# A change to a kernel

A Trainium2 kernel in Tile. Each change is traced through the code before it is run; then its result is given, and at the end why.

## The inputs

From the reference program:

~~~python
kernel_name = 'mk_perceiver_d2_seqx_r4_3895b4'
~~~

The reference program's inputs, by name, type and shape:

~~~text
x: float32 [64, 32, 256]
ctx_1024: float32 [64, 257, 256]
mask_SxS2_ik1: int32 [32, 257]
L0_xattn_Wq: float32 [256, 256]
L0_xattn_bq: float32 [256]
L0_xattn_Wk: float32 [256, 256]
L0_xattn_bk: float32 [256]
L0_xattn_Wv: float32 [256, 256]
L0_xattn_bv: float32 [256]
L0_attn_ln1_g: float32 [256]
L0_attn_ln1_b: float32 [256]
L0_attn_ln2_g: float32 [256]
L0_attn_ln2_b: float32 [256]
L0_attn_time_decay: float32 [256]
L0_attn_time_first: float32 [256]
L0_attn_tm_k: float32 [1, 1, 256]
L0_attn_tm_v: float32 [1, 1, 256]
L0_attn_tm_r: float32 [1, 1, 256]
L0_attn_Wk: float32 [256, 256]
L0_attn_Wv: float32 [256, 256]
L0_attn_Wr: float32 [256, 256]
L0_attn_Wo: float32 [256, 256]
L0_attn_cm_k: float32 [1, 1, 256]
L0_attn_cm_r: float32 [1, 1, 256]
L0_attn_Wck: float32 [1024, 256]
L0_attn_Wcr: float32 [256, 256]
L0_attn_Wcv: float32 [256, 1024]
L0_ffn_Wg: float32 [256, 8]
L0_ffn_We: float32 [8, 256, 256]
L0_ffn_be: float32 [8, 256]
L1_xattn_wq: float32 [256, 256]
L1_xattn_wk: float32 [128, 256]
L1_xattn_wv: float32 [128, 256]
L1_xattn_wo: float32 [256, 256]
L1_xattn_ln_gamma: float32 [256]
L1_xattn_ln_beta: float32 [256]
L1_attn_in_proj_w: float32 [1024, 256]
L1_attn_in_proj_b: float32 [1024]
L1_attn_conv_w: float32 [512, 1, 4]
L1_attn_conv_b: float32 [512]
L1_attn_x_proj_w: float32 [33, 512]
L1_attn_x_proj_b: float32 [33]
L1_attn_A_log: float32 [512, 16]
L1_attn_D: float32 [512]
L1_attn_out_proj_w: float32 [256, 512]
L1_attn_out_proj_b: float32 [256]
L1_attn_ln_gamma: float32 [256]
L1_attn_ln_beta: float32 [256]
L1_ffn_gate_w: float32 [8, 256]
L1_ffn_gate_b: float32 [8]
L1_ffn_rms_w: float32 [8]
L1_ffn_w1: float32 [8, 256, 512]
L1_ffn_b1: float32 [8, 512]
L1_ffn_w2: float32 [8, 512, 256]
L1_ffn_b2: float32 [8, 256]
~~~

## The kernel

This version passes the check below. Parts that the changes do not touch are left out, as marked.

~~~python
from contextlib import ExitStack
import concourse.bass as bass
import concourse.tile as tile
from concourse import mybir
from concourse.masks import make_identity
from concourse._compat import with_exitstack
F32 = mybir.dt.float32
BF16 = mybir.dt.bfloat16
I32 = mybir.dt.int32
AF = mybir.ActivationFunctionType
ALU = mybir.AluOpType
AX = mybir.AxisListType
P = 128
NB, T, S, D = 64, 32, 257, 256
NTOK = NB * T
NT = NTOK // P
NBLK = 4
BT = NTOK // NBLK
NEG = -1.0e9
BIG = -1.0e38
MAGIC = 12582912.0
LN_EPS = 1e-5
RMS_EPS = 1e-6
F32_EPS = 1.1920928955078125e-07
_CHAN = [
# ... lines 26 to 32 left out
    ("L1_ffn_b1", 32),
]
CHAN_AT, _n = {}, 0
for _name, _k in _CHAN:
    CHAN_AT[_name] = _n
    _n += _k
NCHAN = _n
class Ctx:
    def after(self, later, earlier):
        self.tc.add_manual_dep(
            later.ins, earlier.ins.name,
            mybir.DependencyInfo(mybir.DependencyClass.NoSync, mybir.DependencyReason.DATA), reason="order",
        )
def _consts(k):
    nc, c = k.nc, k.const
    k.ident = c.tile([P, P], F32, name="ident", tag="ident")
    make_identity(nc, k.ident)
    k.identb = c.tile([P, P], BF16, name="identb", tag="identb")
    nc.vector.tensor_copy(k.identb, k.ident)
    k.ones = c.tile([P, P], F32, name="ones", tag="ones")
    nc.gpsimd.memset(k.ones, 1.0)
    k.bmask = c.tile([P, 4], F32, name="bmask", tag="bmask")
    nc.vector.tensor_reduce(k.bmask, k.ident.rearrange("p (j n) -> p j n", n=32), AX.X, ALU.add)
    k.chan = c.tile([P, NCHAN], F32, name="chan", tag="chan")
    nc.scalar.dma_start(k.chan, k.i["chan"])
def _chan(k, name, j=0):
    at = CHAN_AT[name] + j
    return k.chan[:, at : at + 1]
def _rsqrt(k, out, in_, scale, eps):
    nc, n, f = k.nc, in_.shape[0], in_.shape[1]
    v = k.small.tile([P, 16], F32, name="rs_v", tag="rs_v")[:n, :f]
    r = k.small.tile([P, 16], F32, name="rs_r", tag="rs_r")[:n, :f]
    t = k.small.tile([P, 16], F32, name="rs_t", tag="rs_t")[:n, :f]
    nc.gpsimd.tensor_scalar(v, in_, scale, eps, ALU.mult, ALU.add)
    nc.scalar.activation(r, v, AF.Ln)
    nc.scalar.activation(r, r, AF.Exp, scale=-0.5)
    nc.gpsimd.tensor_tensor(t, r, r, ALU.mult)
    nc.gpsimd.tensor_tensor(t, t, v, ALU.mult)
    nc.gpsimd.tensor_scalar(t, t, -0.5, 1.5, ALU.mult, ALU.add)
    nc.gpsimd.tensor_tensor(out, r, t, ALU.mult)
def _stats(k, tiles, tag):
    nc = k.nc
    mv = k.small.tile([P, 4, 2], F32, name="mv", tag=f"mv{tag}")
    for j, t in enumerate(tiles):
        st = k.small.tile([P, 6], F32, name="st", tag="st")
        nc.vector.bn_stats(st, t)
        nc.vector.bn_aggr(mv[:, j, :], st)
    rstd = k.small.tile([P, 4], F32, name="rstd", tag=f"rstd{tag}")
    _rsqrt(k, rstd, mv[:, :, 1], 1.0, LN_EPS)
    return mv, rstd
def _norm(k, out, x, mv, rstd, j):
    k.nc.vector.tensor_scalar(out, x, mv[:, j, 0:1], rstd[:, j : j + 1], ALU.subtract, ALU.mult)
def _to_channels(k, tiles, evac, new=None):
    for c in range(2):
        ps = new([P, BT], "tps") if new else k.psa.tile([P, BT], F32, name="tps", tag="a")
        for j, t in enumerate(tiles):
            k.nc.tensor.transpose(ps[:, j * P : (j + 1) * P], t[:, c * P : (c + 1) * P], k.ident)
        evac(c, ps)
def _load_w(k, pool, name, nk, n, eng=None):
    t = pool.tile([P, nk, n], F32, name=f"w_{name}", tag=f"w_{name}")
    (eng or k.nc.sync).dma_start(t, k.i[name].rearrange("(k p) n -> p k n", p=P))
    return t
def stage0(k):
    nc, i = k.nc, k.i
    with ExitStack() as es:
        w = es.enter_context(k.tc.tile_pool(name="w0", bufs=1))
        blk = es.enter_context(k.tc.tile_pool(name="blk0", bufs=2))
        ld = es.enter_context(k.tc.tile_pool(name="ld0", bufs=2))
        wk = es.enter_context(k.tc.tile_pool(name="wk0", bufs=2))
        wq = _load_w(k, w, "L0_xattn_WqT", 2, D)
        wkk = _load_w(k, w, "L0_xattn_Wk", 2, D)
        wv = _load_w(k, w, "L0_xattn_WvT", 2, D)
        bv = w.tile([1, D], F32, name="bv", tag="bv")
        nc.scalar.dma_start(bv, i["L0_xattn_bv"])
        mask = w.tile([P, S], I32, name="mask", tag="mask")
        for j in range(4):
            nc.scalar.dma_start(mask[32 * j : 32 * j + 32, :], i["mask_SxS2_ik1"])
        off = w.tile([P, S], I32, name="off", tag="off")
        nc.vector.tensor_scalar(off, mask, 0.0, None, ALU.is_equal)
        neg = w.tile([P, S], F32, name="neg", tag="neg")
        nc.gpsimd.memset(neg, NEG)
        for b in range(NBLK):
            xs = k.x[4 * b : 4 * b + 4]
            mv, rstd = _stats(k, xs, "0")
            xn = []
            for j in range(4):
                t = wk.tile([P, D], F32, name="xn", tag="xn", bufs=4)
                _norm(k, t, xs[j], mv, rstd, j)
                xn.append(t)
            xnT = blk.tile([P, 2, BT], F32, name="xnT", tag="xnT", bufs=1)
            _to_channels(k, xn, lambda c, ps: nc.scalar.copy(xnT[:, c, :], ps))
            qT = blk.tile([P, 2, BT], F32, name="qT", tag="qT", bufs=1)
            for o in range(2):
                ps = k.psa.tile([P, BT], F32, name="qps", tag="a")
# ... lines 127 to 129 left out
            qk = blk.tile([P, 2, BT], F32, name="qk", tag="qk")
            for d in range(2):
                ps = k.psa.tile([P, BT], F32, name="qkps", tag="a")
# ... lines 133 to 135 left out
            qb = k.small.tile([P, 4], F32, name="qb", tag="qb")
            ps = k.psb.tile([P, 4], F32, name="qbps", tag="b")
# ... lines 138 to 144 left out
            for j in range(4):
                g = 4 * b + j
                cT = ld.tile([P, 2, 4, S], F32, name="cT", tag="cT")
                nc.sync.dma_start(cT, i["ctxT"][g])
                cn = ld.tile([P, 4, 2, D], F32, name="cn", tag="cn")
                for e in range(4):
                    nc.sync.dma_start(cn[:, e], i["ctx"][4 * g + e, 0 : 2 * P, :].rearrange("(m p) d -> p m d", p=P))
                cl = ld.tile([4, D], F32, name="cl", tag="cl")
                nc.sync.dma_start(cl, i["ctx"][4 * g : 4 * g + 4, 2 * P, :])
                _quant_ctx(k, g, cT, cn, cl, wk)
                sc = k.psa.tile([P, S], F32, name="sc", tag="a")
# ... lines 156 to 162 left out
                s = wk.tile([P, S], F32, name="s", tag="s")
                nc.vector.tensor_scalar(s, sc, qb[:, j : j + 1], None, ALU.add)
                nc.vector.copy_predicated(s, off, neg)
                nm = k.small.tile([P, 1], F32, name="nm", tag="nm")
                nc.vector.tensor_reduce(nm, s, AX.X, ALU.max, negate=True)
                sm = k.small.tile([P, 1], F32, name="sm", tag="sm")
                p = wk.tile([P, S], F32, name="p", tag="p")
                nc.scalar.activation(p, s, AF.Exp, bias=nm, accum_out=sm)
                rs = k.small.tile([P, 1], F32, name="rs", tag="rs")
                nc.vector.reciprocal(rs, sm)
                pl = k.small.tile([P, 4], F32, name="pl", tag="pl")
                nc.vector.tensor_scalar(pl, k.bmask, p[:, 2 * P : 2 * P + 1], None, ALU.mult)
                pt_ps = k.psb.tile([P, 3, P], F32, name="pt_ps", tag="b")
# ... lines 176 to 178 left out
                pt = wk.tile([P, 3, P], F32, name="pt", tag="pt")
                nc.scalar.copy(pt[:, 0:2, :], pt_ps[:, 0:2, :])
                nc.scalar.copy(pt[0:4, 2, :], pt_ps[0:4, 2, :])
                av_ps = k.psb.tile([P, D], F32, name="av_ps", tag="b")
# ... lines 183 to 187 left out
                av = wk.tile([P, D], F32, name="av", tag="av")
                nc.scalar.activation(av, av_ps, AF.Copy, scale=rs)
                avT_ps = k.psb.tile([P, 2, P], F32, name="avT_ps", tag="b")
                for c in range(2):
                    nc.tensor.transpose(avT_ps[:, c, :], av[:, c * P : (c + 1) * P], k.ident)
                avT = wk.tile([P, 2, P], F32, name="avT", tag="avT")
                nc.scalar.copy(avT, avT_ps)
                o_ps = k.psb.tile([P, D], F32, name="o_ps", tag="b")
# ... lines 196 to 199 left out
def _quant_ctx(k, g, cT, cn, cl, pool):
    nc = k.nc
    ss = k.small.tile([P, 9], F32, name="ss", tag="q_ss9")
    am = k.small.tile([P, 9], F32, name="am", tag="q_am9")
    nc.gpsimd.memset(ss[:, 8:9], float(D))
    nc.gpsimd.memset(am[:, 8:9], 1.0)
    for t in range(8):
        junk = pool.tile([P, D], F32, name="junk", tag="junk", bufs=1)
        nc.scalar.activation(junk, cn[:, t % 4, t // 4, :], AF.Square, accum_out=ss[:, t : t + 1])
    junk = pool.tile([P, D], F32, name="junk", tag="junk", bufs=1)
    nc.scalar.activation(junk[0:4], cl, AF.Square, accum_out=ss[0:4, 8:9])
    nc.vector.tensor_reduce(am[:, 0:8].rearrange("p (m e) -> p e m", m=2), cn, AX.X, ALU.max, apply_absolute_value=True)
    nc.vector.tensor_reduce(am[0:4, 8:9], cl, AX.X, ALU.max, apply_absolute_value=True)
    rr = k.small.tile([P, 9], F32, name="rr", tag="q_rr9")
    _rsqrt(k, rr, ss, 1.0 / D, RMS_EPS)
    sq = k.small.tile([P, 2, 9], F32, name="sq", tag="q_sq9")
    _steps(k, am, rr, sq[:, 0, :], sq[:, 1, :])
    nc.gpsimd.tensor_copy(k.cdq[:, 8 * g : 8 * g + 8], sq[:, 1, 0:8])
    nc.gpsimd.tensor_copy(k.dql[:, g : g + 1], sq[0:4, 1, 8:9])
    sqT_ps = k.psb.tile([18, P], F32, name="sqT_ps", tag="b")
    nc.tensor.transpose(sqT_ps, sq.rearrange("p a t -> p (a t)"), k.ident)
    sqT = pool.tile([18, P], F32, name="sqT", tag="sqT", bufs=2)
# ... lines 222 to 226 left out
    scb = pool.tile([P, 4, S], F32, name="scb", tag="scb", bufs=2)
    nc.sync.dma_start(scb, k.steps[g, 0].partition_broadcast(P))
    r = pool.tile([P, 2, 4, S], F32, name="r", tag="q_r", bufs=1)
    nc.gpsimd.tensor_tensor(r, cT, scb.unsqueeze(1).to_broadcast([P, 2, 4, S]), ALU.mult)
    cq = pool.tile([P, 2, 4, S], BF16, name="cq", tag="cq", bufs=2)
    nc.vector.tensor_scalar(cq, r, MAGIC, MAGIC, ALU.add, ALU.subtract)
    nc.sync.dma_start(k.cq[g], cq)
def _steps(k, am, rr, sc, dq):
    nc = k.nc
    nc.vector.tensor_tensor(am, am, rr, ALU.mult)
    nc.vector.tensor_scalar(am, am, 1e-5, None, ALU.max)
    nc.vector.tensor_scalar(dq, am, 1.0 / 127.0, None, ALU.mult)
    nc.vector.reciprocal(sc, am)
    nc.vector.tensor_scalar(sc, sc, 127.0, None, ALU.mult)
    nc.vector.tensor_tensor(sc, sc, rr, ALU.mult)
def _quant_rows(k, src, rr, ints, dq):
    nc = k.nc
    am = k.small.tile([P, 4], F32, name="am", tag="q_am")
    nc.vector.tensor_reduce(am, src, AX.X, ALU.max, apply_absolute_value=True)
    sc = k.small.tile([P, 4], F32, name="qsc", tag="q_sc")
    _steps(k, am, rr, sc, dq)
    for t in range(4):
        nc.vector.tensor_scalar(src[:, t, :], src[:, t, :], sc[:, t : t + 1], MAGIC, ALU.mult, ALU.add)
    nc.vector.tensor_scalar(ints, src, MAGIC, 127.0, ALU.subtract, ALU.min)
def _shift_mix(k, pool, hT, names):
    nc = k.nc
    d = pool.tile([P, 2, 16, T], F32, name="d", tag="mix", bufs=4)
# ... lines 254 to 260 left out
    for n in names:
        o = pool.tile([P, 2, 16, T], F32, name="mix", tag="mix", bufs=4)
        for c in range(2):
            nc.vector.scalar_tensor_tensor(o[:, c], d[:, c], _chan(k, n, c), hT[:, c, :, 0:T], ALU.mult, ALU.add)
        outs.append(o.rearrange("p c b t -> p c (b t)"))
    return outs
def stage1(k):
    nc, i = k.nc, k.i
    with ExitStack() as es:
        w = es.enter_context(k.tc.tile_pool(name="w1", bufs=1))
        u = es.enter_context(k.tc.tile_pool(name="u1", bufs=12))
        wk = es.enter_context(k.tc.tile_pool(name="wk1", bufs=1))
# ... lines 273 to 275 left out
        wdec = w.tile([P, 2], F32, name="wdec", tag="wdec")
        at = CHAN_AT["L0_attn_time_decay"]
        nc.scalar.activation(wdec, k.chan[:, at : at + 2], AF.Exp)
        nc.vector.tensor_scalar(wdec, wdec, -1.0, None, ALU.mult)
        at = CHAN_AT["L0_attn_time_first"]
        uw = w.tile([P, 2], F32, name="uw", tag="uw")
        nc.vector.tensor_tensor(uw, wdec, k.chan[:, at : at + 2], ALU.add)
        def padded(name, fill, shape=(16, T + 1)):
            t = w.tile([P, *shape], F32, name=name, tag=name)
            nc.gpsimd.memset(t, fill)
            return t
        wt, kp, e1b, e2b, e2bv = [], [], [], [], []
        for c in range(2):
# ... lines 289 to 295 left out
        def seq(t):
            return t.rearrange("p b t -> p (b t)")
        def new(name):
            return u.tile([P, 16, T], F32, name=name, tag="u")
        def new_p(name):
            return u.tile([P, 16, T + 1], F32, name=name, tag="u")
        def project(wname, xT, o):
            ps = k.psa.tile([P, 16, T], F32, name="prj", tag="a")
            for c in range(2):
                nc.tensor.matmul(
                    ps.rearrange("p b t -> p (b t)"), wT[wname][:, c, o * P : (o + 1) * P], xT[:, c, :],
                    start=c == 0, stop=c == 1,
                )
            return ps
        def norm_to(hT, xs, scales, g, b):
            def evac(c, ps):
                nc.scalar.activation(
                    hT[:, c, :, 1:], ps.rearrange("p (b t) -> p b t", t=T), AF.Identity,
                    bias=_chan(k, b, c), scale=_chan(k, g, c),
                )
            hn = []
            for j in range(4):
                t = wk.tile([P, D], F32, name="hn", tag="hn", bufs=4)
                nc.vector.tensor_scalar(t, xs[j], scales[0][:, j, 0:1], scales[1][:, j : j + 1], ALU.subtract, ALU.mult)
                hn.append(t)
            _to_channels(k, hn, evac)
        for b in range(NBLK):
            xs = k.x[4 * b : 4 * b + 4]
            mv, rstd = _stats(k, xs, "1")
            xn = []
            for j in range(4):
                t = wk.tile([P, D], F32, name="xn", tag="xn", bufs=6)
                nc.gpsimd.tensor_scalar(t, xs[j], mv[:, j, 0:1], rstd[:, j : j + 1], ALU.subtract, ALU.mult)
                xn.append(t)
            r2 = k.small.tile([P, 4], F32, name="r2", tag="r2")
            nc.vector.tensor_tensor(r2, rstd, rstd, ALU.mult)
            nc.vector.tensor_tensor(r2, r2, mv[:, :, 1], ALU.mult)
            _rsqrt(k, r2, r2, 1.0, LN_EPS)
            nc.vector.tensor_tensor(r2, r2, rstd, ALU.mult)
            hT = hTs[0]
            norm_to(hT, xs, (mv, r2), "L0_attn_ln1_g", "L0_attn_ln1_b")
            xk, xv, xr = _shift_mix(k, wk, hT, ["L0_attn_tm_k", "L0_attn_tm_v", "L0_attn_tm_r"])
            rw = wk.tile([P, 2, BT], F32, name="rw", tag="rw", bufs=1)
            for c in range(2):
# ... lines 340 to 351 left out
                for t, op, sign in ((e1bc, ALU.max, -1.0), (e2bc, ALU.min, 1.0)):
                    nc.vector.tensor_scalar(t[:, :, 1:], q, uw[:, c : c + 1], 0.0, ALU.subtract, op)
                    nc.scalar.activation(t[:, :, 1:], t[:, :, 1:], AF.Exp, scale=sign)
                nc.gpsimd.tensor_tensor(e2bvc[:, :, 1:], e2bc[:, :, 1:], v, ALU.mult)
                nc.vector.tensor_scalar(e1, q, 0.0, None, ALU.max)
                nc.vector.tensor_scalar(e2, q, 0.0, None, ALU.min)
                nc.scalar.activation(e1, e1, AF.Exp, scale=-1.0)
                nc.scalar.activation(e2, e2, AF.Exp)
                aa, bb = new_p("aa"), new_p("bb")
# ... lines 361 to 371 left out
            for j in range(4):
                ps = k.psb.tile([P, D], F32, name="wo", tag="b")
# ... lines 374 to 382 left out
            for j in range(4):
                ps = k.psa.tile([P, D], F32, name="cr", tag="a")
                for c in range(2):
                    nc.tensor.matmul(ps, xr[:, c, j * P : (j + 1) * P], wT["cr"][:, c, :], start=c == 0, stop=c == 1)
                sg = wk.tile([P, D], F32, name="sg", tag="sg", bufs=4)
                nc.scalar.activation(sg, ps, AF.Sigmoid)
                sgs.append(sg)
                cvs.append(k.psb.tile([P, D], F32, name="cv", tag="b"))
            def up(h):
                ps = k.psa.tile([P, BT], F32, name="ck", tag="a")
                for c in range(2):
                    nc.tensor.matmul(ps, wck[:, c, h * P : (h + 1) * P], xk[:, c, :], start=c == 0, stop=c == 1)
                kk = wk.tile([P, BT], F32, name="kk", tag="kk", bufs=3)
                nc.scalar.activation(kk, ps, AF.Relu)
                nc.gpsimd.tensor_tensor(kk, kk, kk, ALU.mult)
                return kk
            ahead = [up(0), up(1)]
            for h in range(8):
# ... lines 401 to 408 left out
def stage2(k):
    nc, i = k.nc, k.i
    E = 8
    with ExitStack() as es:
        w = es.enter_context(k.tc.tile_pool(name="w2", bufs=1))
        wk = es.enter_context(k.tc.tile_pool(name="wk2", bufs=2))
        wg = _load_w(k, w, "L0_ffn_Wg", 2, E)
        we = w.tile([P, 2, E, D], F32, name="we", tag="we")
        for c in range(2):
            nc.sync.dma_start(we[:, c], i["L0_ffn_We"][:, c * P : (c + 1) * P, :].rearrange("e p d -> p e d"))
        be = w.tile([E, D], F32, name="be", tag="be")
        nc.scalar.dma_start(be, i["L0_ffn_be"])
        before = w.tile([P, E, E], F32, name="before", tag="before")
# ... lines 422 to 424 left out
        for b in range(NBLK):
            xs = k.x[4 * b : 4 * b + 4]
            mv, rstd = _stats(k, xs, "2")
            xn = []
            for j in range(4):
                t = wk.tile([P, D], F32, name="xn", tag="xn", bufs=8)
                _norm(k, t, xs[j], mv, rstd, j)
                xn.append(t)
            xT = wk.tile([P, 2, BT], F32, name="xT", tag="xT")
            _to_channels(k, xn, lambda c, ps: nc.scalar.copy(xT[:, c, :], ps))
            lg = k.psb.tile([P, 4, E], F32, name="lg", tag="b")
# ... lines 436 to 438 left out
            def rows(name):
                return k.small.tile([P, 4], F32, name=name, tag=name)
            def over(t):
                return t.unsqueeze(2).to_broadcast([P, 4, E])
            mx, sm = rows("mx"), rows("sm")
            pr = wk.tile([P, 4, E], F32, name="pr", tag="pr")
# ... lines 445 to 452 left out
            gt = wk.tile([P, 4, E, E], F32, name="gt", tag="gt")
            eq = wk.tile([P, 4, E, E], F32, name="eq", tag="eq")
# ... lines 455 to 458 left out
            rank = wk.tile([P, 4, E], F32, name="rank", tag="rank")
# ... lines 460 to 465 left out
            gT_ps = k.psb.tile([P, BT], F32, name="gT_ps", tag="b")
            for j in range(4):
                nc.tensor.transpose(gT_ps[0:E, j * P : (j + 1) * P], pr[:, j, :], k.ident)
            gT = wk.tile([E, BT], F32, name="gT", tag="gT")
            nc.scalar.copy(gT, gT_ps[0:E, :])
            for j in range(4):
                r = slice(j * P, (j + 1) * P)
                ps = k.psb.tile([P, D], F32, name="beps", tag="b")
                nc.tensor.matmul(ps, gT[:, r], be, start=True, stop=True)
                nc.vector.tensor_tensor(xs[j], ps, xs[j], ALU.add)
                for e in range(0, E, 2):
                    ps = k.psa.tile([P, 2, D], F32, name="weps", tag="a")
# ... lines 478 to 483 left out
def _weights_quant(k, w, wk):
# ... lines 485 to 487 left out
    for n in ("L1_xattn_wqT", "L1_xattn_wkvT", "L1_xattn_woT"):
        raw[n] = wk.tile([P, 2, D], F32, name=f"raw_{n}", tag=f"raw_{n}", bufs=1)
        nc.sync.dma_start(raw[n], i[n].rearrange("(k p) n -> p k n", p=P))
    sums = wk.tile([P, 4], F32, name="wsums", tag="wsums")
    for j, (_, n, lo, hi) in enumerate(parts):
        nc.vector.tensor_reduce(sums[:, j : j + 1], raw[n][:, :, lo:hi], AX.XY, ALU.add, apply_absolute_value=True)
    tot = k.ps.tile([P, 4], F32, name="wtot", tag="s")
    nc.tensor.matmul(tot, k.ones, sums, start=True, stop=True)
    mw = w.tile([P, 4], F32, name="mw", tag="mw")
    for j, (_, n, lo, hi) in enumerate(parts):
        nc.vector.tensor_scalar(mw[:, j : j + 1], tot[:, j : j + 1], 1.0 / ((hi - lo) * D), 1e-5, ALU.mult, ALU.max)
    sc = wk.tile([P, 4], F32, name="wsc", tag="wsc")
    nc.vector.reciprocal(sc, mw)
    wb = {n: w.tile([P, 2, D], BF16, name=f"b_{n}", tag=f"b_{n}") for n in raw}
    for j, (_, n, lo, hi) in enumerate(parts):
        r = wk.tile([P, 2, D], F32, name="wr", tag="wr")[:, :, 0 : hi - lo]
        nc.vector.tensor_scalar(r, raw[n][:, :, lo:hi], sc[:, j : j + 1], MAGIC, ALU.mult, ALU.add)
        nc.vector.tensor_scalar(r, r, MAGIC, 1.0, ALU.subtract, ALU.min)
        nc.vector.tensor_scalar(wb[n][:, :, lo:hi], r, -1.0, None, ALU.max)
    return wb["L1_xattn_wqT"], wb["L1_xattn_wkvT"], wb["L1_xattn_woT"], mw
def _stage3(k, w, tmp):
    nc, i = k.nc, k.i
    wq, wkv, wo, mw = _weights_quant(k, w, tmp)
    gamma = w.tile([P, D], F32, name="gamma3", tag="gamma3")
    beta = w.tile([P, D], F32, name="beta3", tag="beta3")
    nc.scalar.dma_start(gamma, i["L1_xattn_ln_gamma"].partition_broadcast(P))
    nc.scalar.dma_start(beta, i["L1_xattn_ln_beta"].partition_broadcast(P))
    half = w.tile([P, 2], F32, name="half", tag="half")
    nc.vector.tensor_reduce(half, k.ident.rearrange("p (i l d) -> p l i d", l=2, d=16), AX.XY, ALU.add)
    sel = w.tile([P, T], F32, name="sel", tag="sel")
    nc.vector.tensor_reduce(sel, k.ident.rearrange("p (l n g) -> p n l g", l=2, g=2), AX.XY, ALU.add)
    lgm = w.tile([P, 2, 2], F32, name="lgm", tag="lgm")
    nc.vector.tensor_reduce(lgm, k.ident.rearrange("p (l n g) -> p l g n", l=2, g=2), AX.X, ALU.add)
    diag = w.tile([4, 4, 32], F32, name="diag", tag="diag")
    nc.vector.tensor_copy(diag, k.ident[0:4, 0:4].unsqueeze(2).to_broadcast([4, 4, 32]))
    pick = w.tile([4, 4, 4], F32, name="pick", tag="pick")
    nc.vector.tensor_copy(pick, k.ident[0:4, 0:4].unsqueeze(2).to_broadcast([4, 4, 4]))
    qsc = w.tile([P, 1], F32, name="qsc", tag="qsc")
    nc.vector.tensor_tensor(qsc, mw[:, 0:1], mw[:, 1:2], ALU.mult)
    nc.vector.tensor_scalar(qsc, qsc, 0.25, None, ALU.mult)
    def ps(shape, name, dt=F32):
        return k.ps.tile(shape, dt, name=name, tag="s")
    def block(b):
        xs = k.x[4 * b : 4 * b + 4]
        mv, rstd = _stats(k, xs, "3")
        xn = k.wk3.tile([P, 4, D], F32, name="xn3", tag="xn3", bufs=1)
        for j in range(4):
            _norm(k, xn[:, j, :], xs[j], mv, rstd, j)
        rr = k.small.tile([P, 4], F32, name="rr", tag="q_rr")
        nc.vector.tensor_tensor(rr, rstd, rstd, ALU.mult)
        nc.vector.tensor_tensor(rr, rr, mv[:, :, 1], ALU.mult)
        _rsqrt(k, rr, rr, 1.0, RMS_EPS)
        xq = k.wk3.tile([P, 4, D], BF16, name="xq", tag="xq")
        dq = k.small.tile([P, 4], F32, name="dq", tag="dq")
        _quant_rows(k, xn, rr, xq, dq)
        nc.vector.tensor_scalar(dq, dq, qsc, None, ALU.mult)
        o4 = k.wk3.tile([P, 4, 4, 2, 2, 16], F32, name="o4", tag="o4", bufs=1)
        for j in range(4):
            tile3(b, j, xq, dq, o4)
        ot = [o4[:, j].rearrange("p i l g d -> p (i l g d)") for j in range(4)]
        mv, rstd = _stats(k, ot, "3b")
        y = k.wk3.tile([P, 4, D], F32, name="y3", tag="xn3", bufs=1)
        for j in range(4):
            _norm(k, y[:, j, :], ot[j], mv, rstd, j)
        nc.gpsimd.tensor_tensor(y, y, gamma.unsqueeze(1).to_broadcast([P, 4, D]), ALU.mult)
        nc.gpsimd.tensor_tensor(y, y, beta.unsqueeze(1).to_broadcast([P, 4, D]), ALU.add)
        ss = k.small.tile([P, 4], F32, name="ss", tag="q_ss")
        for j in range(4):
            junk = k.wk3.tile([P, D], F32, name="junk", tag="junk", bufs=1)
            nc.scalar.activation(junk, y[:, j, :], AF.Square, accum_out=ss[:, j : j + 1])
        rr = k.small.tile([P, 4], F32, name="rr", tag="q_rr")
        _rsqrt(k, rr, ss, 1.0 / D, RMS_EPS)
        yq = k.wk3.tile([P, 4, D], BF16, name="yq", tag="xq")
        dy = k.small.tile([P, 4], F32, name="dy", tag="dq")
        _quant_rows(k, y, rr, yq, dy)
        nc.vector.tensor_scalar(dy, dy, mw[:, 3:4], None, ALU.mult)
        for j in range(4):
            yqT_ps = ps([P, 2, P], "yqT_ps", BF16)
            for c in range(2):
                nc.tensor.transpose(yqT_ps[:, c, :], yq[:, j, c * P : (c + 1) * P], k.identb)
            yqT = k.wk3.tile([P, 2, P], BF16, name="yqT", tag="xqT")
            nc.scalar.copy(yqT, yqT_ps)
            wo_ps = ps([P, D], "wo_ps")
            for c in range(2):
                nc.tensor.matmul(wo_ps, yqT[:, c, :], wo[:, c, :], start=c == 0, stop=c == 1)
            nc.vector.scalar_tensor_tensor(xs[j], wo_ps, dy[:, j : j + 1], xs[j], ALU.mult, ALU.add)
    def tile3(b, j, xq, dq, o4):
        g = 4 * b + j
        cq = k.wk3.tile([P, 2, 4, S], BF16, name="cq3", tag="cq3")
        nc.sync.dma_start(cq, k.cq[g])
        kb = k.wk3.tile([P, 4, S], F32, name="kb", tag="kb", bufs=1)
        nc.sync.dma_start(kb, k.steps[g, 1].partition_broadcast(P))
        xqT_ps = ps([P, 2, P], "xqT_ps", BF16)
        for c in range(2):
            nc.tensor.transpose(xqT_ps[:, c, :], xq[:, j, c * P : (c + 1) * P], k.identb)
        xqT = k.wk3.tile([P, 2, P], BF16, name="xqT", tag="xqT")
        nc.scalar.copy(xqT, xqT_ps)
        q_ps = ps([P, D], "q_ps")
        for c in range(2):
            nc.tensor.matmul(q_ps, xqT[:, c, :], wq[:, c, :], start=c == 0, stop=c == 1)
        q = k.wk3.tile([P, D], F32, name="q", tag="q", bufs=1)
# ... lines 589 to 592 left out
        qm = k.wk3.tile([P, 4, 2, T, 2], F32, name="qm", tag="qm")
# ... lines 594 to 598 left out
        vr = k.wk3.tile([4, P], F32, name="vr", tag="vr", bufs=1)
        nc.scalar.activation(vr, vr_ps, AF.Copy, scale=k.dql[:, g : g + 1])
        vl_ps = ps([4, 4, P], "vl_ps")
        for e in range(4):
            nc.tensor.matmul(vl_ps[:, e, :], pick[:, e, :], vr, start=True, stop=True)
        vl = k.wk3.tile([4, 4, P], F32, name="vl", tag="vl", bufs=1)
        nc.vector.tensor_tensor(vl, vl_ps, diag.rearrange("i j c -> i (j c)").unsqueeze(1).to_broadcast([4, 4, P]), ALU.mult)
        oT_ps = k.pso.tile([P, 4, 2, 2 * T], F32, name="oT_ps", tag="o")
        sm = k.small.tile([P, 4, 4], F32, name="sm", tag="sm3")
        last_of = None
        v = None
        for e in range(4):
# ... lines 611 to 613 left out
            kT = k.wk3.tile([P, S], F32, name="kT", tag="kT", bufs=3)
            nc.vector.tensor_tensor(kT, kT_ps, kb[:, e, :], ALU.mult)
            if e % 2 == 0:
# ... lines 617 to 624 left out
                v = k.wk3.tile([P, 2, 2, P], F32, name="v", tag="v")
                nc.scalar.copy(v, v_ps)
            p = k.wk3.tile([P, 4, S], F32, name="p", tag="p")
            nm = k.small.tile([P, 4], F32, name="nm", tag="nm3")
# ... lines 629 to 636 left out
            pl = k.wk3.tile([4, P], F32, name="pl", tag="pl")
            nc.scalar.copy(pl, pl_ps)
            pts = []
            for m in range(2):
# ... lines 641 to 643 left out
                pt = k.wk3.tile([P, 4, P], F32, name="pt", tag="pt", bufs=3)
# ... lines 645 to 647 left out
                else:
                    nc.scalar.activation(pt, pt_ps, AF.Copy, scale=k.cdq[:, at : at + 1])
                pts.append(pt)
            ob = oT_ps[:, e].rearrange("p l q -> p (l q)")
# ... lines 652 to 661 left out
        rs = k.small.tile([P, 4, 4], F32, name="rs", tag="rs3")
        nc.vector.reciprocal(rs, sm)
        nc.vector.tensor_scalar(rs, rs, mw[:, 2:3], None, ALU.mult)
        rsm = k.small.tile([P, 4, 4, 4], F32, name="rsm", tag="rsm", bufs=2)
# ... lines 666 to 675 left out
        rt = k.small.tile([P, 2, 4, 2], F32, name="rt", tag="rt3")
        nc.scalar.copy(rt.rearrange("p g i l -> p l g i"), rt_ps)
        od = k.wk3.tile([P, 4 * T, 2], F32, name="od", tag="od", bufs=1)
# ... lines 679 to 687 left out
        )
    return block
def _stage4(k, w, wk):
    nc, i = k.nc, k.i
    N, C = 16, 4
# ... lines 693 to 695 left out
    bx = w.tile([2 * N, 1], F32, name="bx", tag="bx")
    nc.scalar.dma_start(bx, i["L1_attn_x_proj_b"][0 : 2 * N, :])
    bdt = w.tile([P, 1], F32, name="bdt", tag="bdt")
    nc.scalar.dma_start(bdt, i["L1_attn_x_proj_b"][2 * N, :].partition_broadcast(P))
    bout = w.tile([1, D], F32, name="bout", tag="bout")
    nc.scalar.dma_start(bout, i["L1_attn_out_proj_b"])
    gamma = w.tile([P, D], F32, name="gamma4", tag="gamma4")
    beta = w.tile([P, D], F32, name="beta4", tag="beta4")
    nc.scalar.dma_start(gamma, i["L1_attn_ln_gamma"].partition_broadcast(P))
    nc.scalar.dma_start(beta, i["L1_attn_ln_beta"].partition_broadcast(P))
    A = w.tile([P, C, N], F32, name="A", tag="A")
# ... lines 707 to 709 left out
    wdt = w.tile([P, C, P], F32, name="wdt", tag="wdt")
    nc.vector.tensor_copy(wdt, wx[:, :, 2 * N : 2 * N + 1].to_broadcast([P, C, P]))
    xpads = []
    for n in range(2):
        xpads.append(w.tile([P, 16, T + 3], F32, name=f"xpad{n}", tag=f"xpad{n}"))
        nc.gpsimd.memset(xpads[n][:, :, 0:3], 0.0)
    def ph(shape, name):
        return k.psh.tile(shape, F32, name=name, tag="h")
    def tmp(shape, name):
        return wk.tile(shape, F32, name=name, tag="t4", bufs=4)
    def block(b):
        xs = k.x[4 * b : 4 * b + 4]
        mv, rstd = _stats(k, xs, "4")
        xn = []
        for j in range(4):
            t = wk.tile([P, D], F32, name="xn4", tag="xn4", bufs=4)
            _norm(k, t, xs[j], mv, rstd, j)
            xn.append(t)
        xT = wk.tile([P, 2, BT], F32, name="xT4", tag="xT4")
        _to_channels(k, xn, lambda c, ps: nc.scalar.copy(xT[:, c, :], ps), ph)
        def project(o):
            ps = ph([P, BT], "inps")
            for c in range(2):
                nc.tensor.matmul(ps, win[:, c, o * P : (o + 1) * P], xT[:, c, :], start=c == 0, stop=c == 1)
            return ps
        xc = wk.tile([P, C, 16, T], F32, name="xc", tag="xc", bufs=1)
        for c in range(C):
# ... lines 737 to 754 left out
        rows = k.dram.tile([2 * N, BT], F32, name="rows", tag="rows", bufs=2)
# ... lines 756 to 759 left out
        dt = wk.tile([P, BT], F32, name="dt", tag="dt")
        e_, u_, l_ = (tmp([P, BT], n) for n in ("e_", "u_", "l_"))
        nc.scalar.activation(dt, dt_ps, AF.Identity, bias=bdt)
        nc.scalar.activation(e_, dt_ps, AF.Abs, bias=bdt)
        nc.scalar.activation(e_, e_, AF.Exp, scale=-1.0)
        nc.vector.tensor_scalar(u_, e_, 1.0, None, ALU.add)
        nc.scalar.activation(l_, u_, AF.Ln)
        nc.vector.scalar_tensor_tensor(e_, u_, 1.0, e_, ALU.subtract, ALU.subtract)
        nc.scalar.activation(u_, l_, AF.Exp, scale=-1.0)
        nc.vector.tensor_tensor(e_, e_, u_, ALU.mult)
        nc.vector.tensor_tensor(l_, l_, e_, ALU.subtract)
        nc.vector.scalar_tensor_tensor(dt, dt, 0.0, l_, ALU.max, ALU.add)
        dtx = wk.tile([P, C, BT], F32, name="dtx", tag="dtx", bufs=1)
# ... lines 773 to 775 left out
        for c in range(C):
            nc.scalar.activation(y[:, c, :], y[:, c, :], AF.Copy, scale=_chan(k, "L1_attn_D", c))
        bc_rows = rows.rearrange("(two n) t -> n two t", two=2)
        for n in range(N):
            bc = wk.tile([P, 2, BT], F32, name="bc", tag="bc", bufs=2)
            nc.sync.dma_start(bc, bc_rows[n].partition_broadcast(P))
            for c2 in range(0, C, 2):
                g = wk.tile([P, 2, BT], F32, name="g", tag="g", bufs=3)
                nc.gpsimd.tensor_tensor(g, dtx[:, c2 : c2 + 2], bc[:, 0:1, :].to_broadcast([P, 2, BT]), ALU.mult)
                hc = wk.tile([P, 2, BT], F32, name="hc", tag="hc", bufs=2)
                for c in range(2):
                    h = ph([P, BT], "h")
                    nc.scalar.activation(h, dt, AF.Exp, scale=A[:, c2 + c, n : n + 1])
                    nc.vector.tensor_tensor_scan(h, h, g[:, c, :], 0.0, ALU.mult, ALU.add)
                    nc.vector.tensor_tensor(hc[:, c, :], h, bc[:, 1, :], ALU.mult)
# ... lines 791 to 794 left out
            nc.gpsimd.tensor_tensor(y[:, c], y[:, c], zs, ALU.mult)
        for j in range(4):
            _norm(k, xn[j], xs[j], mv, rstd, j)
            ps = ph([P, D], "outps")
            for c in range(C):
                nc.tensor.matmul(ps, y[:, c, j * P : (j + 1) * P], wout[:, c, :], start=c == 0, stop=False)
            nc.tensor.matmul(ps, k.ones[0:1, :], bout, start=False, stop=True)
            nc.vector.tensor_tensor(xn[j], ps, xn[j], ALU.add)
        mv, rstd = _stats(k, xn, "4b")
        for j in range(4):
            _norm(k, xn[j], xn[j], mv, rstd, j)
            nc.gpsimd.tensor_tensor(xn[j], xn[j], gamma, ALU.mult)
            nc.gpsimd.tensor_tensor(xs[j], xs[j], beta, ALU.add)
            nc.gpsimd.tensor_tensor(xs[j], xs[j], xn[j], ALU.add)
    return block
def _stage5(k, w, wk, out):
    nc, i = k.nc, k.i
    E, H = 8, 4
    wg = _load_w(k, w, "L1_ffn_gate_wT", 2, E)
    bg = w.tile([1, E], F32, name="bg", tag="bg")
    nc.scalar.dma_start(bg, i["L1_ffn_gate_b"])
    rms = w.tile([P, E], F32, name="rms", tag="rms")
    nc.scalar.dma_start(rms, i["L1_ffn_rms_w"].partition_broadcast(P))
    b2 = w.tile([E, D], F32, name="b2", tag="b2")
    nc.scalar.dma_start(b2, i["L1_ffn_b2"])
    w1d = i["L1_ffn_w1"].rearrange("e (c p) h -> e p c h", p=P)
    w2d = i["L1_ffn_w2"].rearrange("e (q p) d -> e p q d", p=P)
    def ps(shape, name):
        return k.ps.tile(shape, F32, name=name, tag="s")
    bs_ps = ps([P, 2], "bs_ps")
    for o in range(2):
        nc.tensor.matmul(bs_ps[:, o : o + 1], b2[:, o * P : (o + 1) * P], k.ones[0:E, 0:1], start=True, stop=True)
    b2s = w.tile([P, 2], F32, name="b2s", tag="b2s")
    nc.vector.tensor_copy(b2s, bs_ps)
    def block(b):
        xs = k.x[4 * b : 4 * b + 4]
        mv, rstd = _stats(k, xs, "5")
        xn = []
        for j in range(4):
            t = wk.tile([P, D], F32, name="xn5", tag="xn5", bufs=3)
            _norm(k, t, xs[j], mv, rstd, j)
            xn.append(t)
        xT = wk.tile([P, 2, BT], F32, name="xT5", tag="xT5", bufs=1)
        _to_channels(k, xn, lambda c, ps: nc.scalar.copy(xT[:, c, :], ps), ps)
        lg_ps = ps([P, 4, E], "lg_ps")
        for j in range(4):
            nc.tensor.matmul(lg_ps[:, j, :], k.ones[0:1, :], bg, start=True, stop=False)
            for c in range(2):
                nc.tensor.matmul(lg_ps[:, j, :], xT[:, c, j * P : (j + 1) * P], wg[:, c, :], start=False, stop=c == 1)
        def rows(name):
            return k.small.tile([P, 4], F32, name=name, tag=name)
        def over(t):
            return t.unsqueeze(2).to_broadcast([P, 4, E])
        lg = k.small.tile([P, 4, E], F32, name="lg", tag="lg", bufs=1)
        sq = k.small.tile([P, 4, E], F32, name="sq", tag="sq", bufs=1)
        nc.vector.tensor_copy(lg, lg_ps)
        nc.vector.tensor_tensor(sq, lg, lg, ALU.mult)
        ms, mx, gt, gn = rows("ms"), rows("mx"), rows("gt"), rows("gn")
        nc.vector.tensor_reduce(ms, sq, AX.X, ALU.add)
        _rsqrt(k, ms, ms, 1.0 / E, F32_EPS)
        nc.vector.tensor_tensor(lg, lg, over(ms), ALU.mult)
        nc.vector.tensor_tensor(lg, lg, rms.unsqueeze(1).to_broadcast([P, 4, E]), ALU.mult)
        nc.vector.tensor_reduce(mx, lg, AX.X, ALU.max)
        nc.vector.tensor_tensor(lg, lg, over(mx), ALU.subtract)
        nc.scalar.activation(lg, lg, AF.Exp, scale=2.0)
        nc.vector.tensor_reduce(gt, lg, AX.X, ALU.add)
        nc.vector.reciprocal(gt, gt)
        nc.vector.tensor_scalar(gn, gt, 1e-6, None, ALU.add)
        nc.vector.reciprocal(gn, gn)
        nc.vector.tensor_tensor(gt, gt, gn, ALU.mult)
        acc = [k.psacc.tile([P, BT], F32, name="acc", tag="acc") for _ in range(2)]
        w1, w2 = {}, {}
        def up(h):
            e, q = divmod(h, H)
            if q == 0:
                w1[e] = wk.tile([P, 2, H * P], F32, name="w1", tag="w1")
                w2[e] = wk.tile([P, H, D], F32, name="w2", tag="w2")
                nc.sync.dma_start(w1[e], w1d[e])
                nc.sync.dma_start(w2[e], w2d[e])
            u = ps([P, BT], "up")
            for c in range(2):
                nc.tensor.matmul(u, w1[e][:, c, q * P : (q + 1) * P], xT[:, c, :], start=c == 0, stop=c == 1)
            t = wk.tile([P, BT], F32, name="hid", tag="hid", bufs=3)
            nc.scalar.activation(t, u, AF.Gelu, bias=_chan(k, "L1_ffn_b1", h))
            return t
        def down(h, t):
            e, q = divmod(h, H)
            for o in range(2):
                nc.tensor.matmul(acc[o], w2[e][:, q, o * P : (o + 1) * P], t, start=h == 0, stop=h == E * H - 1)
        ahead = [up(0), up(1)]
        for h in range(E * H):
            down(h, ahead.pop(0))
            if h + 2 < E * H:
                ahead.append(up(h + 2))
        res = []
        for o in range(2):
            t = wk.tile([P, BT], F32, name="res", tag="hid", bufs=3)
            nc.scalar.activation(t, acc[o], AF.Identity, bias=b2s[:, o : o + 1])
            res.append(t)
        for j in range(4):
            rT = ps([P, D], "rT")
            for o in range(2):
                nc.tensor.transpose(rT[:, o * P : (o + 1) * P], res[o][:, j * P : (j + 1) * P], k.ident)
            t = wk.tile([P, D], F32, name="o5", tag="xn5", bufs=3)
            nc.vector.scalar_tensor_tensor(t, rT, gt[:, j : j + 1], xs[j], ALU.mult, ALU.add)
            nc.sync.dma_start(out[(4 * b + j) * P : (4 * b + j + 1) * P, :], t)
    return block
def layer1(k, out):
    with ExitStack() as es:
        def pool(name, bufs, **kw):
            return es.enter_context(k.tc.tile_pool(name=name, bufs=bufs, **kw))
        psum = dict(space=bass.MemoryType.PSUM)
        k.psh, k.psacc, k.pso, k.ps = pool("psh", 2, **psum), pool("psacc", 2, **psum), pool("pso", 1, **psum), pool("ps", 3, **psum)
        w3, w4, w5 = pool("w3", 1), pool("w4", 1), pool("w5", 1)
        with k.tc.tile_pool(name="tmp3", bufs=1) as tmp:
            s3 = _stage3(k, w3, tmp)
        k.wk3, wk4, wk5 = pool("wk3", 2), pool("wk4", 2), pool("wk5", 2)
        s4, s5 = _stage4(k, w4, wk4), _stage5(k, w5, wk5, out)
        s3(0)
        for b in range(NBLK):
            if b + 1 < NBLK:
                s3(b + 1)
            s4(b)
            if b:
                s5(b - 1)
        s5(NBLK - 1)
@with_exitstack
def perceiver_kernel(ctx: ExitStack, tc: tile.TileContext, i: dict, out: bass.AP):
    nc = tc.nc
    k = Ctx()
    k.tc, k.nc, k.i = tc, nc, i
    k.const = ctx.enter_context(tc.tile_pool(name="const", bufs=1))
    k.small = ctx.enter_context(tc.tile_pool(name="small", bufs=3))
    xpool = ctx.enter_context(tc.tile_pool(name="x", bufs=1))
    k.dram = ctx.enter_context(tc.tile_pool(name="dram", bufs=1, space=bass.MemoryType.DRAM))
    k.x = []
    for t in range(NT):
        xt = xpool.tile([P, D], F32, name=f"x{t}", tag=f"x{t}")
        nc.sync.dma_start(xt, i["x"][t * P : (t + 1) * P, :])
        k.x.append(xt)
    _consts(k)
    k.cq = k.dram.tile([NT, P, 2, 4, S], BF16, name="cq", tag="cq")
    k.steps = k.dram.tile([NT, 2, 4, S], F32, name="steps", tag="steps")
    k.cdq = k.const.tile([P, 8 * NT], F32, name="cdq", tag="cdq")
    k.dql = k.const.tile([4, NT], F32, name="dql", tag="dql")
    with ExitStack() as es:
        k.psa = es.enter_context(tc.tile_pool(name="psa", bufs=4, space=bass.MemoryType.PSUM))
        k.psb = es.enter_context(tc.tile_pool(name="psb", bufs=4, space=bass.MemoryType.PSUM))
        stage0(k)
        stage1(k)
        stage2(k)
    layer1(k, out)
def _layouts(inputs):
    import numpy as np
    a = {n: np.asarray(v) for n, v in inputs.items()}
    c = np.ascontiguousarray
    ctx = a["ctx_1024"]
    o = {
        "x": a["x"].reshape(NTOK, D),
        "ctx": ctx,
        "ctxT": ctx.reshape(NT, 4, S, 2, P).transpose(0, 4, 3, 1, 2),
        "mask_SxS2_ik1": a["mask_SxS2_ik1"],
        "L0_xattn_WqT": a["L0_xattn_Wq"].T,
        "L0_xattn_Wk": a["L0_xattn_Wk"],
        "L0_xattn_WvT": a["L0_xattn_Wv"].T,
        "L0_xattn_bv": a["L0_xattn_bv"][None, :],
    }
    for n in ("Wg", "We", "be"):
        o[f"L0_ffn_{n}"] = a[f"L0_ffn_{n}"]
    o["L1_xattn_wqT"] = a["L1_xattn_wq"].reshape(8, 2, 16, D).transpose(3, 1, 0, 2).reshape(D, D)
    o["L1_xattn_wkvT"] = np.concatenate([a["L1_xattn_wk"], a["L1_xattn_wv"]]).T
    o["L1_xattn_woT"] = a["L1_xattn_wo"].T
    for n in ("L1_xattn_ln_gamma", "L1_xattn_ln_beta", "L1_attn_ln_gamma", "L1_attn_ln_beta", "L1_attn_A_log"):
        o[n] = a[n]
    for n in ("in_proj", "x_proj", "out_proj"):
# ... lines 970 to 980 left out
    o["chan"] = np.concatenate([a[n].reshape(m, P).T for n, m in _CHAN], axis=1)
    return {n: c(v) for n, v in o.items()}
def kernel(**inputs):
    import concourse.bacc as bacc
# ... lines 985 to 987 left out
    for name, a in _layouts(inputs).items():
        arrays[f"in_{name}_dram"] = a
        args[name] = nc.dram_tensor(f"in_{name}_dram", a.shape, mybir.dt.from_np(a.dtype), kind="ExternalInput").ap()
    out = nc.dram_tensor("out_0_dram", (NTOK, D), F32, kind="ExternalOutput").ap()
    with tile.TileContext(nc) as tc:
        perceiver_kernel(tc, args, out)
    r = run_bass_kernel_spmd(nc, [arrays], core_ids=[0])
    return r.results[0]["out_0_dram"].reshape(NB, T, D)
~~~

## The check

Each version is built for the chip and then run in the instruction-level simulator with its race detector on. The run must end, and the outputs must be finite and agree with the reference within bounds. A version can fail by a data race, a semaphore race, a deadlock, NaN or inf, wrong values, a read of memory that it has not written, or a refusal by the build. The simulator fills memory that was never written with NaN and refuses most reads of bytes that still belong to an earlier tile. Tile gives a tile its slot at its first write; tiles of one tag take their slots in the order in which the code first writes them, while other ready work may be reordered; a deadlock over slots is found when the kernel is built.

## Change 1, to the kernel above

~~~diff
--- before.py
+++ after.py
@@ -58,11 +58,11 @@
 def _chan(k, name, j=0):
     at = CHAN_AT[name] + j
     return k.chan[:, at : at + 1]
-def _rsqrt(k, out, in_, scale, eps):
+def _rsqrt(k, out, in_, scale, eps, tag="0"):
     nc, n, f = k.nc, in_.shape[0], in_.shape[1]
-    v = k.small.tile([P, 16], F32, name="rs_v", tag="rs_v")[:n, :f]
-    r = k.small.tile([P, 16], F32, name="rs_r", tag="rs_r")[:n, :f]
-    t = k.small.tile([P, 16], F32, name="rs_t", tag="rs_t")[:n, :f]
+    v = k.small.tile([P, f], F32, name="rs_v", tag=f"rs_v{tag}")[:n]
+    r = k.small.tile([P, f], F32, name="rs_r", tag=f"rs_r{tag}")[:n]
+    t = k.small.tile([P, f], F32, name="rs_t", tag=f"rs_t{tag}")[:n]
     nc.gpsimd.tensor_scalar(v, in_, scale, eps, ALU.mult, ALU.add)
     nc.scalar.activation(r, v, AF.Ln)
     nc.scalar.activation(r, r, AF.Exp, scale=-0.5)
@@ -74,11 +74,11 @@
     nc = k.nc
     mv = k.small.tile([P, 4, 2], F32, name="mv", tag=f"mv{tag}")
     for j, t in enumerate(tiles):
-        st = k.small.tile([P, 6], F32, name="st", tag="st")
+        st = k.small.tile([P, 6], F32, name="st", tag=f"st{tag}")
         nc.vector.bn_stats(st, t)
         nc.vector.bn_aggr(mv[:, j, :], st)
     rstd = k.small.tile([P, 4], F32, name="rstd", tag=f"rstd{tag}")
-    _rsqrt(k, rstd, mv[:, :, 1], 1.0, LN_EPS)
+    _rsqrt(k, rstd, mv[:, :, 1], 1.0, LN_EPS, tag)
     return mv, rstd
 def _norm(k, out, x, mv, rstd, j):
     k.nc.vector.tensor_scalar(out, x, mv[:, j, 0:1], rstd[:, j : j + 1], ALU.subtract, ALU.mult)
@@ -536,7 +536,7 @@
         rr = k.small.tile([P, 4], F32, name="rr", tag="q_rr")
         nc.vector.tensor_tensor(rr, rstd, rstd, ALU.mult)
         nc.vector.tensor_tensor(rr, rr, mv[:, :, 1], ALU.mult)
-        _rsqrt(k, rr, rr, 1.0, RMS_EPS)
+        _rsqrt(k, rr, rr, 1.0, RMS_EPS, "3r")
         xq = k.wk3.tile([P, 4, D], BF16, name="xq", tag="xq")
         dq = k.small.tile([P, 4], F32, name="dq", tag="dq")
         _quant_rows(k, xn, rr, xq, dq)
@@ -556,7 +556,7 @@
             junk = k.wk3.tile([P, D], F32, name="junk", tag="junk", bufs=1)
             nc.scalar.activation(junk, y[:, j, :], AF.Square, accum_out=ss[:, j : j + 1])
         rr = k.small.tile([P, 4], F32, name="rr", tag="q_rr")
-        _rsqrt(k, rr, ss, 1.0 / D, RMS_EPS)
+        _rsqrt(k, rr, ss, 1.0 / D, RMS_EPS, "3r")
         yq = k.wk3.tile([P, 4, D], BF16, name="yq", tag="xq")
         dy = k.small.tile([P, 4], F32, name="dy", tag="dq")
         _quant_rows(k, y, rr, yq, dy)
@@ -820,7 +820,7 @@
     w1d = i["L1_ffn_w1"].rearrange("e (c p) h -> e p c h", p=P)
     w2d = i["L1_ffn_w2"].rearrange("e (q p) d -> e p q d", p=P)
     def ps(shape, name):
-        return k.ps.tile(shape, F32, name=name, tag="s")
+        return k.psu.tile(shape, F32, name=name, tag="u")
     bs_ps = ps([P, 2], "bs_ps")
     for o in range(2):
         nc.tensor.matmul(bs_ps[:, o : o + 1], b2[:, o * P : (o + 1) * P], k.ones[0:E, 0:1], start=True, stop=True)
@@ -851,7 +851,7 @@
         nc.vector.tensor_tensor(sq, lg, lg, ALU.mult)
         ms, mx, gt, gn = rows("ms"), rows("mx"), rows("gt"), rows("gn")
         nc.vector.tensor_reduce(ms, sq, AX.X, ALU.add)
-        _rsqrt(k, ms, ms, 1.0 / E, F32_EPS)
+        _rsqrt(k, ms, ms, 1.0 / E, F32_EPS, "5r")
         nc.vector.tensor_tensor(lg, lg, over(ms), ALU.mult)
         nc.vector.tensor_tensor(lg, lg, rms.unsqueeze(1).to_broadcast([P, 4, E]), ALU.mult)
         nc.vector.tensor_reduce(mx, lg, AX.X, ALU.max)
@@ -903,8 +903,9 @@
     with ExitStack() as es:
         def pool(name, bufs, **kw):
             return es.enter_context(k.tc.tile_pool(name=name, bufs=bufs, **kw))
+        k.small = pool("small1", 2)
         psum = dict(space=bass.MemoryType.PSUM)
-        k.psh, k.psacc, k.pso, k.ps = pool("psh", 2, **psum), pool("psacc", 2, **psum), pool("pso", 1, **psum), pool("ps", 3, **psum)
+        k.psh, k.ps, k.pso, k.psu, k.psacc = (pool(n, bufs, **psum) for n, bufs in (("psh", 2), ("ps", 2), ("pso", 1), ("psu", 1), ("psacc", 2)))
         w3, w4, w5 = pool("w3", 1), pool("w4", 1), pool("w5", 1)
         with k.tc.tile_pool(name="tmp3", bufs=1) as tmp:
             s3 = _stage3(k, w3, tmp)
@@ -924,7 +925,6 @@
     k = Ctx()
     k.tc, k.nc, k.i = tc, nc, i
     k.const = ctx.enter_context(tc.tile_pool(name="const", bufs=1))
-    k.small = ctx.enter_context(tc.tile_pool(name="small", bufs=3))
     xpool = ctx.enter_context(tc.tile_pool(name="x", bufs=1))
     k.dram = ctx.enter_context(tc.tile_pool(name="dram", bufs=1, space=bass.MemoryType.DRAM))
     k.x = []
@@ -938,6 +938,7 @@
     k.cdq = k.const.tile([P, 8 * NT], F32, name="cdq", tag="cdq")
     k.dql = k.const.tile([4, NT], F32, name="dql", tag="dql")
     with ExitStack() as es:
+        k.small = es.enter_context(tc.tile_pool(name="small0", bufs=3))
         k.psa = es.enter_context(tc.tile_pool(name="psa", bufs=4, space=bass.MemoryType.PSUM))
         k.psb = es.enter_context(tc.tile_pool(name="psb", bufs=4, space=bass.MemoryType.PSUM))
         stage0(k)
~~~

### Trace

1. The hunks, in order.
 - `_rsqrt`: gains `tag="0"`. Tiles `v`, `r`, `t` become `[P, f]` under `rs_v{tag}`, `rs_r{tag}`, `rs_t{tag}`, sliced `[:n]`.
 - `_stats`: `st` moves to `st{tag}`, and the tag is passed to `_rsqrt`.
 - stage 3 block: two calls pass `"3r"`.
 - `_stage5`: `ps` takes its tiles from `k.psu`, tag `u`, instead of `k.ps`, tag `s`.
 - `_stage5` gate: `_rsqrt(..., "5r")`.
 - `layer1`: a new `k.small = pool("small1", 2)`. The PSUM pools become psh 2, ps 2, pso 1, psu 1, psacc 2.
 - `perceiver_kernel`: the kernel-wide `small` pool goes, and `small0` with 3 buffers opens in the stage 0 to 2 stack.

2. `_rsqrt` shapes. From `_stats`, `in_` is `mv[:, :, 1]`, shape `[128, 4]`, so `v` is `[128, 4]`, and `[:n]` with n = 128 keeps all rows. From `_quant_ctx`, `ss` is `[128, 9]`, giving `[128, 9]` under `rs_v0`. Stage 0's `_stats(k, xs, "0")` uses the same tag at width 4. Tiles of one tag share slots sized to the largest, so 9 columns govern. Every element of `v`, `r` and `t` is written in full by the first instruction on it before any read. Shapes agree.

3. Does any use of `k.small` fall outside a live pool? `small0` is opened before `stage0(k)` and its stack closes after `stage2(k)`. `_consts` prints no use of `k.small`. `layer1` assigns `small1` before `_stage3`, and the blocks look up `k.small` when they run. `k.cdq` and `k.dql`, which do cross from stage 0 to layer 1, are in `k.const`. Nothing printed carries a small tile across the boundary.

4. PSUM space in layer 1. Before: 2 + 2 + 1 + 3 = 8 banks. After: 2 + 2 + 1 + 1 + 2 = 8. The largest stage 5 tile, `[P, BT]` with BT = 2048 / 4 = 512 fp32, is 2048 bytes, one bank. The Trainium skill's PSUM page gives 8 banks of 2 KiB per partition, so it fits exactly.

5. `small1` with 2 buffers in place of 3. `mv4` and `rstd4` live through a stage 4 block, one of each per block; the second `_stats` there uses `"4b"`. In stage 3, `dq` and `dy` share tag `dq` and `rr` twice uses `q_rr`; `dq`'s readers in `tile3` are given earlier than `dy`'s write. `lg` and `sq` keep `bufs=1`, and `gt` is one tile per block. No printed line needs three live tiles of one of these tags.

6. `k.ps` with 2 buffers in stage 3. `xqT_ps` is written, copied to `xqT`, and released; `q_ps` follows. `yqT_ps` and `wo_ps` likewise. The `kT_ps`, `pt_ps` and `v_ps` lines in `tile3` are partly left out, so their simultaneous demand is not settled here.

7. Stage 5's single `u` slot, the one-tile uses first. `bs_ps` is read by `tensor_copy(b2s, bs_ps)` and is then done. `lg_ps` is read by `tensor_copy(lg, lg_ps)`. In `up(h)`, two matmuls fill `u` and the Gelu into `hid` ends it; `up(1)` waits for that Gelu, which needs only a `hid` slot. `hid` has 3 slots, with at most two tiles ahead of `down`. `rT` is read by `scalar_tensor_tensor` into `o5`. Each of these is drained by work that does not depend on a later `u` tile, so they serialize but move.

8. `_to_channels(k, xn, ..., ps)` in stage 5 is different. `new([P, BT], "tps")` is called once per `c`, and the loop order is c = 0 over j = 0..3, `evac`, then c = 1 over j = 0..3, `evac`. Each `xn` tile is therefore read twice: once into the c = 0 bank, once into the c = 1 bank. The inputs come from `t = wk.tile([P, D], F32, name="xn5", tag="xn5", bufs=3)`, taken four times. Can four tiles pass through three slots?

9. Old code, block 0. The norms write t0, t1, t2 to the three `xn5` slots; t3's first write needs one back. t0 is freed only after all its accessors, the last being the c = 1, j = 0 transpose. With three `s` slots, the c = 1 `tps` can hold its own bank while the c = 0 bank is still missing j = 3. The scheduler may issue c = 1, j = 0 as ready work ahead of c = 0, j = 3. That frees t0, t3 is written, and both banks finish. First-write order also holds, c = 0's tile before c = 1's. So the tight `bufs=3` rests on two banks being open together.

10. New code, block 0. c = 0 `tps` takes the only `u` slot at its j = 0 transpose; j = 1 and j = 2 follow. Then:
 - c = 0, j = 3 transpose reads t3, which has not been written;
 - t3's `_norm` waits for a free `xn5` slot, so for t0, t1 or t2 to be released;
 - t0's release waits for the c = 1, j = 0 transpose; t1 and t2 likewise for c = 1, j = 1 and j = 2;
 - those transposes write the c = 1 `tps`, whose first write waits for the `u` slot;
 - the `u` slot is released after c = 0's `evac`, `nc.scalar.copy(xT[:, 0, :], ps)`, which reads all 512 columns and so waits for c = 0, j = 3.
 The chain closes on itself.

11. Can a reorder break it? Putting c = 1 first is excluded, as tiles of one tag are first written in code order, and it would be symmetric anyway. No earlier tile holds something that could be freed: `bs_ps` is already gone, and in block 0 `xn5` has no earlier `o5` users. No other pool supplies either tile, since `new` is stage 5's `ps` and goes only to `k.psu`. The wait is unconditional.

12. Stage 4's call passes `ph`, with `psh` at 2 and `xn4` at `bufs=4`, so four tiles fit and that call is free of the cycle. Stages 0 to 2 use `psa` with 4 buffers and at least four slots for their transposed tiles.

13. Weighing. The tag renames, the pool split and the bank total hold on the printed lines, and the unseen `tile3` lines cannot undo step 10. The single `u` bank together with three `xn5` slots forms a cycle on every schedule at the first stage 5 block, and slot deadlocks are found when the kernel is built. The forecast is a deadlock.

Verdict before the run: it deadlocks (chance of passing: 3 in 100).

### Result

The version deadlocked.

~~~text
DeadlockException: Deadlock detected!
Tile w1_9876 (needed by I-9878, InstDMACopy from kernel.py::872) is waiting for a slot of tag 'w1' (without tag= or offset=, a tile's tag is its name) of pool 'wk5' (bufs=2); all of that tag's slots are held by w1_9814, w1_9844.
Tile w2_9877 (needed by I-9879, InstDMACopy from kernel.py::873) is waiting for a slot of tag 'w2' (without tag= or offset=, a tile's tag is its name) of pool 'wk5' (bufs=2); all of that tag's slots are held by w2_9815, w2_9845.
Tile tps_9764 (needed by I-9765, InstMatmult from kernel.py::89) is waiting for a slot of tag 'u' of pool 'psu' (bufs=1); all of that tag's slots are held by tps_9758.
Tile xn5_9755 (needed by I-9756, InstTensorScalarPtr from kernel.py::84) is waiting for a slot of tag 'xn5' (without tag= or offset=, a tile's tag is its name) of pool 'wk5' (bufs=3); all of that tag's slots are held by xn5_9749, xn5_9751, xn5_9753.
Tile mv_12987 (needed by I-12990, InstBNStatsAggregate from kernel.py::79) is waiting for a slot of tag 'mv5' of pool 'small1' (bufs=2); all of that tag's slots are held by mv_11988, mv_9725.
Tile st_12994 (needed by I-12995, InstBNStats from kernel.py::78) is waiting for a slot of tag 'st5' of pool 'small1' (bufs=2); all of that tag's slots are held by st_12988, st_12991.
If the tiles on a line above must be live at the same time, raise bufs= for their tag or give some of them another tag.
  line 993, in kernel: with tile.TileContext(nc) as tc:
~~~

## Trying a fix

Step 10 found it: `tps_9764` waits for the one `u` slot of `psu`, held by `tps_9758`, while `xn5_9755` waits on three held `xn5` slots. Four normalized tiles must be live together, so `xn5` needs four slots; `psu` can stay at one bank, as PSUM is full.

~~~diff
--- before.py
+++ after.py
@@ -832,5 +832,5 @@
         xn = []
         for j in range(4):
-            t = wk.tile([P, D], F32, name="xn5", tag="xn5", bufs=3)
+            t = wk.tile([P, D], F32, name="xn5", tag="xn5", bufs=4)
             _norm(k, t, xs[j], mv, rstd, j)
             xn.append(t)
@@ -896,5 +896,5 @@
             for o in range(2):
                 nc.tensor.transpose(rT[:, o * P : (o + 1) * P], res[o][:, j * P : (j + 1) * P], k.ident)
-            t = wk.tile([P, D], F32, name="o5", tag="xn5", bufs=3)
+            t = wk.tile([P, D], F32, name="o5", tag="xn5", bufs=4)
             nc.vector.scalar_tensor_tensor(t, rT, gt[:, j : j + 1], xs[j], ALU.mult, ALU.add)
             nc.sync.dma_start(out[(4 * b + j) * P : (4 * b + j + 1) * P, :], t)
~~~

With four slots, all c = 0 transposes can run and `evac` frees `u` before c = 1. The `w1`, `w2`, `mv5` and `st5` waits then clear, being downstream. The cost is 1 KiB of SBUF per partition; dropping stage 0 to 2 tags and one buffer from the small pool likely frees more. No `s` or `h` tile waits in the message, so stages 3 and 4 look clear. SBUF space and a hidden fault remain the risks. Chance of passing: 88 in 100.

The patched version passed the check.

The pass confirms that four `xn5` slots end the deadlock, that SBUF holds the added 1 KiB per partition, and that no second fault was hidden from the check; the patched version was not run on a chip. The patch cures the fault and gives up only that space, with all of change 1 kept. The `o5` hunk was not tested alone. Untested, the transposes could instead take the two `psacc` banks, before `acc` needs them.

## Why change 1 failed

The rule, from the code and the message: four tiles cannot pass through three slots of their tag while one PSUM bank serves both passes of the transpose, because each input tile is read again in the second pass.

Before the change `bufs=3` was enough. `k.ps` had 3 banks, so the c = 1 tile could open beside the c = 0 tile and free the first `xn5` slot.

On a chip. The build stops while the instructions are being ordered, so no program exists and nothing reaches a chip.

The trace in hindsight. The forecast was right. Step 10 decided it: its chain is the one the message prints. Step 9's order, in which c = 1 runs ahead in the passing kernel, is inferred: that kernel's schedule was not shown. Step 6 rested on left-out lines of `tile3` and left the demand on `k.ps` open; the patched version keeps `k.ps` at 2 buffers and passes, which settles that doubt. The trace named no second fault, and the run of the patched version showed none.

To carry over. When a PSUM pool loses buffers, check each loop that reads a set of input tiles once per output tile: if the inputs' tag has fewer slots than the set, the loop needs all its output tiles, two here, open at once.
